# A change to a kernel

A Trainium2 kernel in raw Bass for eight cores. Each change is traced through the code before it is run; then its result is given, and at the end why.

## The inputs

From the reference program:

~~~python
kernel_name = 'mk_sandwich_d1_jaxref_1024_231fb4'
def setup_inputs(seed: int = 0):
    np.random.seed(seed)
    _w = jnp.asarray
    def _L0_attn_setup():
        import jax, jax.numpy as jnp
        import numpy as np
        import math
        N_HEAD = 16
        N_KV_HEAD = 4
        WINDOW = 512
        EPS = 1e-06
        def _rotate_half(t):
            t1, t2 = jnp.split(t, 2, axis=-1)
            return jnp.concatenate([-t2, t1], axis=-1)
        def _rope_tables(T, head_dim):
            theta = 1.0 / 10000.0 ** (jnp.arange(0, head_dim, 2, dtype=jnp.float32) / head_dim)
            pos = jnp.arange(T, dtype=jnp.float32)
            freqs = jnp.outer(pos, theta)
            cos = jnp.concatenate([jnp.cos(freqs), jnp.cos(freqs)], axis=-1)
            sin = jnp.concatenate([jnp.sin(freqs), jnp.sin(freqs)], axis=-1)
            return (cos, sin)
        key = jax.random.key(seed)
        k1, k2, k3, k4 = jax.random.split(key, 4)
        B, T, C = (1, 2048, 1024)
        kv_out = 2 * N_KV_HEAD * (C // N_HEAD)
        x = jax.random.normal(k1, (B, T, C), dtype=jnp.float32)
        Wq = jax.random.normal(k2, (C, C), dtype=jnp.float32) * 0.02
        Wkv = jax.random.normal(k3, (kv_out, C), dtype=jnp.float32) * 0.02
        Wproj = jax.random.normal(k4, (C, C), dtype=jnp.float32) * 0.02
        return {'x': x, 'Wq': Wq, 'Wkv': Wkv, 'Wproj': Wproj}
    _L0_attn_in = _L0_attn_setup()
    def _L0_ffn_setup():
        import jax, jax.numpy as jnp
        import numpy as np
        B, S, D = (4, 2048, 1024)
        N_EXPERTS, EXPERT_SIZE = (16, 256)
        WIDTH = N_EXPERTS * EXPERT_SIZE
        key = jax.random.key(seed)
        k_x, k_w1, k_w2, k_g = jax.random.split(key, 4)
        x = jax.random.normal(k_x, (B, S, D), dtype=jnp.float32)
        w1 = jax.random.normal(k_w1, (D, WIDTH), dtype=jnp.float32) / np.sqrt(D).astype(np.float32)
        b1 = jnp.zeros((WIDTH,), dtype=jnp.float32)
        w2 = jax.random.normal(k_w2, (WIDTH, D), dtype=jnp.float32) / np.sqrt(WIDTH).astype(np.float32)
        b2 = jnp.zeros((D,), dtype=jnp.float32)
        return {'x': x, 'w1': w1, 'b1': b1, 'w2': w2, 'b2': b2}
    _L0_ffn_in = _L0_ffn_setup()
    _d = {
        "L0_attn_x": _L0_attn_in["x"],
        "L0_attn_Wq": _L0_attn_in["Wq"],
        "L0_attn_Wkv": _L0_attn_in["Wkv"],
        "L0_attn_Wproj": _L0_attn_in["Wproj"],
        "L0_ffn_w1": _L0_ffn_in["w1"],
        "L0_ffn_b1": _L0_ffn_in["b1"],
        "L0_ffn_w2": _L0_ffn_in["w2"],
        "L0_ffn_b2": _L0_ffn_in["b2"],
    }
    _x0 = _d["L0_attn_x"]
    _d["L0_attn_x"] = jax.random.normal(jax.random.fold_in(jax.random.key(seed), 1), (16, 2048, 1024), dtype=_x0.dtype)
    del _x0
    return _d
~~~

## The kernel

This version passes the check below.

~~~python
import contextlib
import numpy as np
import ml_dtypes
import concourse.bass as bass
import concourse.mybir as mybir
from concourse.bass_utils import run_bass_kernel_spmd
F32 = mybir.dt.float32
BF16 = mybir.dt.bfloat16
AF = mybir.ActivationFunctionType
OP = mybir.AluOpType
AX = mybir.AxisListType
NCORES = 8
SEQS = 2
T = 2048
D = 1024
NT = T // 128
H = 16
KVH = 4
HD = 64
WIN = 512
DFF = 4096
MFF = DFF // 128
LNEPS = 1e-5
QKEPS = 1e-6
PERM = [0, 4, 1, 5, 2, 6, 3, 7, 8, 12, 9, 13, 10, 14, 11, 15]
NTILES = SEQS * NT
NSUPER = NTILES // 4
QK = D + 256
POSITIONS = 10
F_POS = (1, 2, 3, 4, 5, 6, 8, 9)
F_LAG = 6
W2_SLOT = 10
NF = NTILES * 8
def chunks_of(i):
    t = i % NT
    n = min(t, 4) + 1
    back = [0] + ([n - 1] if n > 1 else []) + list(range(1, n - 1))
    return [i - b for b in back]
def steps_of(i):
    return 2 * len(chunks_of(i)) if i < NTILES else 0
STEP0 = [sum(steps_of(j) for j in range(i)) for i in range(NTILES + 1)]
def step_at(i, p):
    n = len(chunks_of(i)) if i < NTILES else 0
    return p // 5 * n + p % 5 if p % 5 < n else None
def is_masked(i, s):
    c = s % len(chunks_of(i))
    return c == 0 or (c == 1 and i % NT >= 4)
def half_end(k):
    i = k // 2
    return STEP0[i] + (steps_of(i) // 2) * (k % 2 + 1)
TILE_OF = [i for i in range(NTILES) for _ in range(steps_of(i))]
FIRST = [s % len(chunks_of(i)) == 0 for i in range(NTILES) for s in range(steps_of(i))]
VALUES_AT = [POSITIONS * i + p + (2 if p % 5 == 0 else 1)
             for i in range(NTILES) for p in range(POSITIONS) if step_at(i, p) is not None]
ENDED_AT = {VALUES_AT[half_end(k) - 1] + 1: k for k in range(2 * NTILES)}
MASKS = [0]
for _i in range(NTILES):
    for _s in range(steps_of(_i)):
        MASKS.append(MASKS[-1] + int(is_masked(_i, _s)))
SEMS = (
    "d_c", "d_cs", "d_wkv", "d_wq", "d_wp", "d_w1", "d_w2", "d_w2b", "d_b2",
    "d_xa0", "d_xa1", "d_xr0", "d_xr1", "d_xr2", "d_x1w0", "d_x1w1", "d_x1w2", "d_h0", "d_h1",
    "d_hb0", "d_hb1", "d_x10", "d_x11", "d_x12", "d_o0", "d_o1",
    "p_t1", "p_kv", "p_q", "p_t2", "p_s", "p_av", "p_pj", "p_t3", "p_f", "p_ff",
    "a_sq", "a_qn", "a_exp", "a_r", "a_f", "a_ln1", "a_ln2", "a_ln3", "a_ln4",
    "v_const", "v_ln1", "v_ln2", "v_ln3", "v_ln4", "v_t1", "v_ss", "v_qkn", "v_rope", "v_t2",
    "v_mask", "v_y", "v_pj", "v_t3", "v_z", "v_out",
    "g_ln1", "g_x1", "g_ln3",
)
def build_nc():
    nc = bass.Bass("TRN2", target_bir_lowering=False)
    x_d = nc.dram_tensor("x", [NTILES, 128, D], F32, kind="ExternalInput").ap()
    wq_d = nc.dram_tensor("wq", [128, 8192], F32, kind="ExternalInput").ap()
    wkv_d = nc.dram_tensor("wkv", [128, 4096], F32, kind="ExternalInput").ap()
    wp_d = nc.dram_tensor("wp", [128, 8192], F32, kind="ExternalInput").ap()
    w1_d = nc.dram_tensor("w1", [128, 32768], F32, kind="ExternalInput").ap()
    w2_d = nc.dram_tensor("w2", [128, 32768], F32, kind="ExternalInput").ap()
    b1_d = nc.dram_tensor("b1f", [128, MFF], F32, kind="ExternalInput").ap()
    b2_d = nc.dram_tensor("b2bc", [128, D], F32, kind="ExternalInput").ap()
    cos_d = nc.dram_tensor("cost", [128, NT * HD], F32, kind="ExternalInput").ap()
    sin_d = nc.dram_tensor("sint", [128, NT * HD], F32, kind="ExternalInput").ap()
    ident_d = nc.dram_tensor("ident", [128, 128], BF16, kind="ExternalInput").ap()
    masks_d = nc.dram_tensor("masks", [128, 256], BF16, kind="ExternalInput").ap()
    x1_d = nc.dram_tensor("x1s", [NTILES, 128, D], F32, kind="Internal").ap()
    w2b_d = nc.dram_tensor("w2b", [128, 32768], BF16, kind="Internal").ap()
    h_d = nc.dram_tensor("hs", [NSUPER, 128, MFF * 512], BF16, kind="Internal").ap()
    y_d = nc.dram_tensor("y", [NTILES, 128, D], F32, kind="ExternalOutput").ap()
    with contextlib.ExitStack() as ctx:
        first = contextlib.ExitStack()
        def sb(name, shape, dt, stack=ctx):
            return stack.enter_context(nc.sbuf_tensor("sb_" + name, shape, dt))
        def ps(name, shape):
            return ctx.enter_context(nc.psum_tensor(name, shape, F32))
        w1 = sb("w1", [128, 32768], BF16)
        hst = [sb(f"hst{p}", [128, 2048], BF16) for p in range(2)]
        ln3T = [sb(f"ln3T{p}", [128, 4096], BF16) for p in range(2)]
        xr = [sb(f"xr{p}", [128, D], F32) for p in range(3)]
        ln3 = sb("ln3", [128, D], BF16)
        b1f = sb("b1f", [128, MFF], F32)
        st = sb("st", [128, 160], F32)
        ident = sb("ident", [128, 128], BF16)
        epsc = sb("epsc", [128, 1], F32)
        wkv = sb("wkv", [128, 4096], BF16, first)
        wq = sb("wq", [128, 8192], BF16, first)
        cost = sb("cost", [128, NT * HD], BF16, first)
        sint = sb("sint", [128, NT * HD], BF16, first)
        sq = sb("sq", [128, QK], BF16, first)
        qn = sb("qn", [128, QK], BF16, first)
        qs = sb("qs", [128, QK], BF16, first)
        qr = sb("qr", [128, QK], BF16, first)
        wp = sb("wp", [128, 8192], BF16, first)
        xa = [sb(f"xa{p}", [128, D], F32, first) for p in range(2)]
        ln1 = sb("ln1", [128, D], BF16, first)
        lnT = sb("lnT", [128, D], BF16, first)
        qT = [sb(f"qT{p}", [128, D], BF16, first) for p in range(2)]
        KT = sb("KT", [128, 6 * 256], BF16, first)
        VR = sb("VR", [128, 6 * 512], BF16, first)
        E = [sb(f"E{p}", [128, 1024], BF16, first) for p in range(4)]
        rs = [sb(f"rs{p}", [128, 512], F32, first) for p in range(2)]
        yT = [sb(f"yT{p}", [128, D], BF16, first) for p in range(2)]
        masks = sb("masks", [128, 256], BF16, first)
        first.close()
        w2 = sb("w2", [128, 32768], BF16)
        hb0 = sb("hb0", [128, MFF * 512], BF16)
        hb = [hb0[:, :], w1[:, 0:16384]]
        after = w1[:, 16384:32768].bitcast(F32)
        x1r = [after[:, p * D:(p + 1) * D] for p in range(3)]
        z = [after[:, (3 + p) * D:(4 + p) * D] for p in range(2)]
        b2r = after[:, 5 * D:6 * D]
        SS = ps("SS", [128, 1024])
        YS = ps("YS", [128, 1024])
        DK = ps("DK", [128, 512])
        DQ0 = ps("DQ0", [128, 512])
        DQ1 = ps("DQ1", [128, 512])
        FB = ps("FB", [128, 512])
        t12 = DQ1[:, :].bitcast(BF16)
        t3 = FB[:, :].bitcast(BF16)
        S = {s: ctx.enter_context(nc.semaphore(s)) for s in SEMS}
        def stats(ln, i):
            base = 48 * (ln - 1) + 16 * (i % 2) if ln < 4 else 16 * (i % 2)
            return (st[:, base:base + 6], st[:, base + 6:base + 12], st[:, base:base + 12],
                    st[:, base + 12:base + 14], st[:, base + 14:base + 15], st[:, base + 15:base + 16])
        ss = st[:, 140:160]
        heads = lambda ap, g: ap.rearrange("p (g w) -> p g w", g=g)
        def f_of(i, p):
            if i < F_LAG or p not in F_POS:
                return None
            return 8 * (i - F_LAG) + F_POS.index(p)
        def groups_until(i, p):
            return 8 * (i - F_LAG) + sum(q < p for q in F_POS) if i >= F_LAG else 0
        F_TWO = 8 * (NTILES - F_LAG)
        def f_bank(f):
            return DQ1 if f >= F_TWO and f % 2 == 1 else FB
        def sync_program(e):
            def load_xa(j):
                if j >= 2:
                    e.wait_ge(S["g_ln1"], j - 1)
                e.dma_start(out=xa[j % 2][:], in_=x_d[j]).then_inc(S[f"d_xa{j % 2}"], 16)
            def load_xr(j):
                if j >= 3:
                    e.wait_ge(S["g_ln3"], j - 2)
                    e.wait_ge(S[f"d_x1w{j % 3}"], 16 * (j // 3))
                e.dma_start(out=xr[j % 3][:], in_=x_d[j]).then_inc(S[f"d_xr{j % 3}"], 16)
            def store_x1(j):
                e.wait_ge(S["g_x1"], j + 1)
                e.dma_start(out=x1_d[j], in_=xr[j % 3][:]).then_inc(S[f"d_x1w{j % 3}"], 16)
            def spill_h(b):
                e.wait_ge(S["a_f"], 4 * b + 4)
                sup, part = b // 8, b % 8
                e.dma_start(out=h_d[sup, :, part * 2048:(part + 1) * 2048],
                            in_=hst[b % 2][:]).then_inc(S[f"d_h{b % 2}"], 16)
            load_xa(0)
            load_xa(1)
            for i in range(NTILES + F_LAG):
                if i + 2 < NTILES:
                    load_xa(i + 2)
                if i < NTILES:
                    load_xr(i)
                if i >= F_LAG:
                    spill_h(2 * (i - F_LAG))
                if 1 <= i <= NTILES:
                    store_x1(i - 1)
                if i >= F_LAG:
                    spill_h(2 * (i - F_LAG) + 1)
            def load_x1(j):
                if j >= 3:
                    e.wait_ge(S["v_out"], j - 2)
                e.dma_start(out=x1r[j % 3], in_=x1_d[j]).then_inc(S[f"d_x1{j % 3}"], 16)
            for p in range(3):
                e.wait_ge(S[f"d_x1w{p}"], 16 * ((NTILES + 2 - p) // 3))
            e.wait_ge(S["p_f"], NF)
            e.dma_start(out=b2r, in_=b2_d).then_inc(S["d_b2"], 16)
            for j in range(3):
                load_x1(j)
            for j in range(NTILES):
                e.wait_ge(S["v_out"], j + 1)
                e.dma_start(out=y_d[j], in_=z[j % 2]).then_inc(S[f"d_o{j % 2}"], 16)
                if j + 3 < NTILES:
                    load_x1(j + 3)
            for p in range(2):
                e.wait_ge(S[f"d_o{p}"], 16 * (NTILES // 2))
        def pool_program(e):
            def w1_part(i):
                e.dma_start(out=w1[:, i * 8192:(i + 1) * 8192],
                            in_=w1_d[:, i * 8192:(i + 1) * 8192]).then_inc(S["d_w1"], 16)
            def w2_cast(i):
                e.dma_start(out=w2b_d[:, i * 4096:(i + 1) * 4096],
                            in_=w2_d[:, i * 4096:(i + 1) * 4096]).then_inc(S["d_w2b"], 16)
            def w2_part(i):
                e.dma_start(out=w2[:, i * 8192:(i + 1) * 8192],
                            in_=w2b_d[:, i * 8192:(i + 1) * 8192]).then_inc(S["d_w2"], 16)
            def ln1_out(j):
                _, _, _, _, rstd, nm = stats(1, j)
                e.wait_ge(S["a_ln1"], j + 1)
                if j >= 1:
                    e.wait_ge(S["p_t1"], j)
                e.tensor_scalar(ln1[:], xa[j % 2][:], nm, rstd, OP.add, OP.mult).then_inc(S["g_ln1"], 1)
            def x1_add(j):
                _, _, _, _, _, nm = stats(2, j)
                e.wait_ge(S["v_pj"], 2 * j + 2)
                e.tensor_scalar(xr[j % 3][:], xr[j % 3][:], nm, 1.0, OP.add, OP.mult).then_inc(S["g_x1"], 1)
            def ln3_out(j):
                _, _, _, _, rstd, nm = stats(3, j)
                e.wait_ge(S["a_ln3"], j + 1)
                if j >= 1:
                    e.wait_ge(S["p_t3"], j)
                e.tensor_scalar(ln3[:], xr[j % 3][:], nm, rstd, OP.add, OP.mult).then_inc(S["g_ln3"], 1)
            e.dma_start(out=ident[:], in_=ident_d).then_inc(S["d_c"], 16)
            e.dma_start(out=masks[:], in_=masks_d).then_inc(S["d_c"], 16)
            e.dma_start(out=b1f[:], in_=b1_d).then_inc(S["d_c"], 16)
            e.dma_start(out=wkv[:], in_=wkv_d).then_inc(S["d_wkv"], 16)
            e.dma_start(out=wq[:], in_=wq_d).then_inc(S["d_wq"], 16)
            e.dma_start(out=cost[:], in_=cos_d).then_inc(S["d_cs"], 16)
            e.dma_start(out=sint[:], in_=sin_d).then_inc(S["d_cs"], 16)
            ln1_out(0)
            e.dma_start(out=wp[:], in_=wp_d).then_inc(S["d_wp"], 16)
            ln1_out(1)
            for i in range(4):
                w1_part(i)
            for i in range(NTILES + 1):
                if i + 2 < NTILES:
                    ln1_out(i + 2)
                if W2_SLOT <= i < W2_SLOT + 8:
                    w2_cast(i - W2_SLOT)
                if i == NTILES - 1:
                    e.wait_ge(S["p_q"], 2 * NTILES)
                    e.wait_ge(S["p_t2"], 2 * NTILES)
                    e.wait_ge(S["d_w2b"], 128)
                    w2_part(0)
                    w2_part(1)
                if 1 <= i <= NTILES:
                    x1_add(i - 1)
                    ln3_out(i - 1)
                if i == NTILES:
                    e.wait_ge(S["p_pj"], 2 * NTILES)
                    w2_part(2)
                    w2_part(3)
            def load_h(b):
                sup_done = 16 * (4 * (b + 1))
                e.wait_ge(S["d_h0"], sup_done)
                e.wait_ge(S["d_h1"], sup_done)
                if b == 1:
                    e.wait_ge(S["p_f"], NF)
                if b >= 2:
                    e.wait_ge(S["p_ff"], 8 * (b - 1))
                e.dma_start(out=hb[b % 2], in_=h_d[b]).then_inc(S[f"d_hb{b % 2}"], 16)
            for b in range(NSUPER):
                load_h(b)
            e.wait_ge(S["d_hb1"], 16 * (NSUPER // 2))
        def pe_program(e):
            def t1(j):
                e.wait_ge(S["g_ln1"], j + 1)
                if j >= 1:
                    e.wait_ge(S["v_t2"], 2 * j)
                for c in range(8):
                    ins = e.transpose(t12[:, c * 128:(c + 1) * 128], ln1[:, c * 128:(c + 1) * 128], ident[:])
                ins.then_inc(S["p_t1"], 1)
            def kv(j):
                e.wait_ge(S["v_t1"], j + 1)
                if j >= 3:
                    e.wait_ge(S["v_pj"], 2 * (j - 2) - 1)
                for c in range(8):
                    ins = e.matmul(DK[:, :], lnT[:, c * 128:(c + 1) * 128], wkv[:, c * 512:(c + 1) * 512],
                                   start=(c == 0), stop=(c == 7))
                ins.then_inc(S["p_kv"], 1)
            def q(j, half):
                if half == 0 and j >= 3:
                    e.wait_ge(S["v_pj"], 2 * (j - 2))
                bank = (DQ0, DQ1)[half]
                for c in range(8):
                    off = c * 1024 + half * 512
                    ins = e.matmul(bank[:, :], lnT[:, c * 128:(c + 1) * 128], wq[:, off:off + 512],
                                   start=(c == 0), stop=(c == 7))
                ins.then_inc(S["p_q"], 1)
            def t2(j, part):
                if part == 0:
                    e.wait_ge(S["v_rope"], j + 1)
                    cols = (0, 1, 2, 3, 8, 9)
                else:
                    e.wait_ge(S["v_t2"], 2 * j + 1)
                    cols = (4, 5, 6, 7)
                for n, c in enumerate(cols):
                    ins = e.transpose(t12[:, n * 128:(n + 1) * 128], qr[:, c * 128:(c + 1) * 128], ident[:])
                ins.then_inc(S["p_t2"], 1)
            def scores(i, s):
                ch = chunks_of(i)
                half, j = s // len(ch), ch[s % len(ch)]
                n = STEP0[i] + s
                e.wait_ge(S["v_t2"], 2 * i + 1 + half)
                if n > 0:
                    e.wait_ge(S["a_exp"], n)
                for h in range(2):
                    ins = e.matmul(SS[:, h * 512:(h + 1) * 512],
                                   KT[h * 64:(h + 1) * 64, (j % 6) * 256 + half * 128:(j % 6) * 256 + half * 128 + 128],
                                   qT[i % 2][h * 64:(h + 1) * 64, half * 512:(half + 1) * 512],
                                   start=True, stop=True)
                ins.then_inc(S["p_s"], 1)
            def attend(n):
                i = TILE_OF[n]
                s = n - STEP0[i]
                ch = chunks_of(i)
                half, c = s // len(ch), s % len(ch)
                j = ch[c]
                if is_masked(i, s):
                    e.wait_ge(S["v_mask"], MASKS[n + 1])
                else:
                    e.wait_ge(S["a_exp"], n + 1)
                if c == 0 and 2 * i + half > 0:
                    e.wait_ge(S["v_y"], 2 * i + half)
                for h in range(2):
                    o = (j % 6) * 512 + (2 * half + h) * 128
                    ins = e.matmul(YS[:, h * 512:(h + 1) * 512], VR[:, o:o + 128],
                                   E[n % 4][:, h * 512:(h + 1) * 512],
                                   start=(c == 0), stop=(c == len(ch) - 1))
                ins.then_inc(S["p_av"], 1)
            def proj(j, half):
                if half == 0:
                    e.wait_ge(S["v_y"], 2 * j + 2)
                if j == 0 and half == 0:
                    e.wait_ge(S["d_wp"], 16)
                e.wait_ge(S["v_qkn"], 3 * min(j + 3, NTILES) - 2 + half)
                bank = (DK, DQ0)[half]
                for c in range(8):
                    off = c * 1024 + half * 512
                    ins = e.matmul(bank[:, :], yT[j % 2][:, c * 128:(c + 1) * 128], wp[:, off:off + 512],
                                   start=(c == 0), stop=(c == 7))
                ins.then_inc(S["p_pj"], 1)
            def t3_out(j, groups):
                e.wait_ge(S["g_ln3"], j + 1)
                if groups > 0:
                    e.wait_ge(S["a_f"], groups)
                for c in range(8):
                    ins = e.transpose(t3[:, c * 128:(c + 1) * 128], ln3[:, c * 128:(c + 1) * 128], ident[:])
                ins.then_inc(S["p_t3"], 1)
            def ffn1(f, turned):
                sup, m = f // 32, f % 32
                if f == 0:
                    e.wait_ge(S["d_w1"], 64)
                e.wait_ge(S["v_t3"], turned)
                if f == F_TWO + 1:
                    e.wait_ge(S["v_t2"], 2 * NTILES)
                if f > 0:
                    e.wait_ge(S["a_f"], f if f <= F_TWO else f - 1)
                for c in range(8):
                    off = (c * 8 + m // 4) * 512 + (m % 4) * 128
                    ins = e.matmul(f_bank(f)[:, :], w1[:, off:off + 128], ln3T[sup % 2][:, c * 512:(c + 1) * 512],
                                   start=(c == 0), stop=(c == 7))
                ins.then_inc(S["p_f"], 1)
            def piece(i, p):
                j = i + 1
                if j < NTILES:
                    if p == 0:
                        t1(j)
                    if p == 1:
                        kv(j)
                    if p in (2, 3):
                        q(j, p - 2)
                if p == 7 and 2 <= i <= NTILES + 1:
                    t3_out(i - 2, groups_until(i, p))
                if p in (5, 6) and 1 <= i <= NTILES:
                    proj(i - 1, p - 5)
                if p in (7, 9) and j < NTILES:
                    t2(j, (p - 7) // 2)
                f = f_of(i, p)
                if f is not None:
                    ffn1(f, max(min(i - 1 if p >= 7 else i - 2, NTILES), 0))
            e.wait_ge(S["d_c"], 48)
            e.wait_ge(S["d_wkv"], 16)
            t1(0)
            kv(0)
            e.wait_ge(S["d_wq"], 16)
            q(0, 0)
            q(0, 1)
            e.wait_ge(S["v_const"], 1)
            t2(0, 0)
            t2(0, 1)
            n = 0
            for i in range(NTILES + F_LAG):
                for p in range(POSITIONS):
                    s = step_at(i, p)
                    if s is not None:
                        scores(i, s)
                    piece(i, p)
                    while n < len(VALUES_AT) and VALUES_AT[n] == POSITIONS * i + p:
                        attend(n)
                        n += 1
            e.wait_ge(S["d_w2"], 64)
            for j in range(NTILES):
                b = j // 4
                e.wait_ge(S[f"d_hb{b % 2}"], 16 * (b // 2 + 1))
                for half in range(2):
                    if j >= 2:
                        e.wait_ge(S["v_z"], 2 * (j - 2) + half + 1)
                    bank = (SS, YS)[j % 2][:, half * 512:(half + 1) * 512]
                    for m in range(MFF):
                        off = m * 1024 + half * 512
                        ins = e.matmul(bank, hb[b % 2][:, m * 512 + (j % 4) * 128:m * 512 + (j % 4) * 128 + 128],
                                       w2[:, off:off + 512], start=(m == 0), stop=(m == MFF - 1))
                    ins.then_inc(S["p_ff"], 1)
        def act_program(e):
            def rstd_of(ln, j):
                _, _, _, mv, rstd, _ = stats(ln, j)
                e.wait_ge(S[f"v_ln{ln}"], j + 1)
                e.activation(rstd, mv[:, 1:2], AF.Ln, bias=epsc[:])
                e.drain()
                e.activation(rstd, rstd, AF.Exp, scale=-0.5).then_inc(S[f"a_ln{ln}"], 1)
            def squares(j, part):
                if part == 0:
                    e.wait_ge(S["p_kv"], j + 1)
                    if j >= 1:
                        e.wait_ge(S["v_ss"], 3 * j)
                    bank, lo, n = DK, D, 256
                else:
                    e.wait_ge(S["p_q"], 2 * j + part)
                    bank, lo, n = (DQ0, DQ1)[part - 1], (part - 1) * 512, 512
                e.activation(sq[:, lo:lo + n], bank[:, 0:n], AF.Square).then_inc(S["a_sq"], 1)
            def norms(j):
                e.wait_ge(S["v_ss"], 3 * j + 3)
                e.activation(ss, ss, AF.Ln)
                e.drain()
                e.activation(ss, ss, AF.Exp, scale=0.5).then_inc(S["a_qn"], 1)
            def exps(i, s):
                n = STEP0[i] + s
                e.wait_ge(S["p_s"], n + 1)
                if n >= 4:
                    e.wait_ge(S["p_av"], n - 3)
                e.activation(E[n % 4][:, :], SS[:, :], AF.Exp, scale=0.125).then_inc(S["a_exp"], 1)
            def recips(k):
                e.wait_ge(S["p_av"], half_end(k))
                if k >= 2:
                    e.wait_ge(S["v_y"], k - 1)
                e.activation(rs[k % 2][0:64, :], YS[64:128, 0:512], AF.Ln)
                e.activation(rs[k % 2][64:128, :], YS[0:64, 512:1024], AF.Ln)
                e.drain()
                e.activation(rs[k % 2][:], rs[k % 2][:], AF.Exp, scale=-1.0).then_inc(S["a_r"], 1)
            def relu(f):
                b = f // 4
                m = f % 32
                e.wait_ge(S["p_f"], f + 1)
                if f % 4 == 0 and b >= 2:
                    e.wait_ge(S[f"d_h{b % 2}"], 16 * (b // 2))
                e.activation(hst[b % 2][:, (f % 4) * 512:(f % 4) * 512 + 512], f_bank(f)[:, :], AF.Relu,
                             bias=b1f[:, m:m + 1]).then_inc(S["a_f"], 1)
            def piece(i, p):
                j = i + 1
                if j < NTILES:
                    if p in (1, 2, 3):
                        squares(j, p - 1)
                    if p == 4:
                        norms(j)
                if p == 3 and i + 2 < NTILES:
                    rstd_of(1, i + 2)
                if p == 7 and 1 <= i <= NTILES:
                    rstd_of(2, i - 1)
                f = f_of(i, p)
                if f is not None:
                    relu(f)
                if p == 9 and 1 <= i <= NTILES:
                    rstd_of(3, i - 1)
            e.wait_ge(S["v_const"], 1)
            rstd_of(1, 0)
            rstd_of(1, 1)
            for part in range(3):
                squares(0, part)
            norms(0)
            e.wait_ge(S["d_c"], 48)
            for i in range(NTILES + F_LAG):
                for p in range(POSITIONS):
                    s = step_at(i, p)
                    if s is not None:
                        exps(i, s)
                    if POSITIONS * i + p in ENDED_AT:
                        recips(ENDED_AT[POSITIONS * i + p])
                    piece(i, p)
            for j in range(NTILES):
                rstd_of(4, j)
        def dve_program(e):
            def ln_stats(ln, j, src):
                lo, hi, both, mv, _, nm = stats(ln, j)
                e.bn_stats(lo, src[:, 0:512])
                e.bn_stats(hi, src[:, 512:1024])
                e.drain()
                e.bn_aggr(mv, both)
                e.drain()
                e.tensor_scalar(nm, mv[:, 0:1], -1.0, None, OP.mult).then_inc(S[f"v_ln{ln}"], 1)
            def ln1_stats(j):
                e.wait_ge(S[f"d_xa{j % 2}"], 16 * (j // 2 + 1))
                if j >= 2:
                    e.wait_ge(S["g_ln1"], j - 1)
                ln_stats(1, j, xa[j % 2])
            def ln3_stats(j):
                e.wait_ge(S["g_x1"], j + 1)
                if j >= 2:
                    e.wait_ge(S["g_ln3"], j - 1)
                ln_stats(3, j, xr[j % 3])
            def t1_out(j):
                e.wait_ge(S["p_t1"], j + 1)
                e.tensor_copy(lnT[:, :], t12[:, :]).then_inc(S["v_t1"], 1)
            def values(j):
                e.wait_ge(S["a_sq"], 3 * j + 1)
                e.wait_ge(S["p_kv"], j + 1)
                slot = VR[:, (j % 6) * 512:(j % 6) * 512 + 512].rearrange("p (u w) -> p u w", u=2)
                vals = DK[:, 256:512].rearrange("p (u w) -> p u w", u=2)
                e.tensor_copy(slot[:, :, 0:64], vals[:, :, 0:64])
                e.tensor_copy(slot[:, :, 192:256], vals[:, :, 64:128])
            def sums(j, part):
                e.wait_ge(S["a_sq"], 3 * j + part + 1)
                if part == 0 and j >= 1:
                    e.wait_ge(S["a_qn"], j)
                lo, n, col, g = ((D, 256, 16, 4), (0, 512, 0, 8), (512, 512, 8, 8))[part]
                e.tensor_reduce(ss[:, col:col + g], heads(sq[:, lo:lo + n], g), AX.X,
                                OP.add).then_inc(S["v_ss"], 1)
            def normalise(j):
                e.wait_ge(S["a_qn"], j + 1)
                e.tensor_scalar(ss, ss, QKEPS, None, OP.add)
                e.drain()
                e.reciprocal(ss, ss)
                e.drain()
                for bank, lo, n, col, g in ((DK, D, 256, 16, 4), (DQ0, 0, 512, 0, 8), (DQ1, 512, 512, 8, 8)):
                    e.tensor_tensor(heads(qn[:, lo:lo + n], g), heads(bank[:, 0:n], g),
                                    ss[:, col:col + g].unsqueeze(2).broadcast_to((128, g, HD)),
                                    OP.mult).then_inc(S["v_qkn"], 1)
            def rope(j):
                o = (j % NT) * HD
                e.drain()
                if j >= 1:
                    e.wait_ge(S["p_t2"], 2 * j)
                e.tensor_tensor(heads(qr[:], 20), heads(qn[:], 20),
                                cost[:, o:o + HD].unsqueeze(1).broadcast_to((128, 20, HD)), OP.mult)
                e.tensor_tensor(heads(qs[:], 20)[:, :, 0:32], heads(qn[:], 20)[:, :, 32:64],
                                sint[:, o:o + 32].unsqueeze(1).broadcast_to((128, 20, 32)), OP.mult)
                e.tensor_tensor(heads(qs[:], 20)[:, :, 32:64], heads(qn[:], 20)[:, :, 0:32],
                                sint[:, o + 32:o + 64].unsqueeze(1).broadcast_to((128, 20, 32)), OP.mult)
                e.drain()
                e.tensor_add(qr[:], qr[:], qs[:]).then_inc(S["v_rope"], 1)
            def t2_out(j, part):
                e.wait_ge(S["p_t2"], 2 * j + part + 1)
                if part == 0:
                    o = (j % 6) * 256
                    e.tensor_copy(KT[:, o:o + 256], t12[:, 512:768])
                e.tensor_copy(qT[j % 2][:, part * 512:(part + 1) * 512], t12[:, 0:512]).then_inc(S["v_t2"], 1)
            def mask(i, s):
                n = STEP0[i] + s
                which = s % len(chunks_of(i))
                e.wait_ge(S["a_exp"], n + 1)
                e.tensor_tensor(heads(E[n % 4][:], 8), heads(E[n % 4][:], 8),
                                masks[:, which * 128:(which + 1) * 128].unsqueeze(1).broadcast_to((128, 8, 128)),
                                OP.mult).then_inc(S["v_mask"], 1)
            def y_out(k):
                i, half = divmod(k, 2)
                e.wait_ge(S["a_r"], k + 1)
                if i >= 2:
                    e.wait_ge(S["p_pj"], 2 * (i - 1))
                for h in range(2):
                    rows = slice(h * 64, (h + 1) * 64)
                    ins = e.tensor_tensor(yT[i % 2][rows, half * 512:(half + 1) * 512],
                                          YS[rows, h * 512:(h + 1) * 512], rs[k % 2][rows, :], OP.mult)
                ins.then_inc(S["v_y"], 1)
            def pj_stats(j, half):
                lo, hi, both, mv, _, nm = stats(2, j)
                e.wait_ge(S["p_pj"], 2 * j + half + 1)
                if half == 0:
                    if j >= 2:
                        e.wait_ge(S["g_x1"], j - 1)
                    e.bn_stats(lo, DK[:, :])
                else:
                    e.bn_stats(hi, DQ0[:, :])
                    e.drain()
                    e.bn_aggr(mv, both).then_inc(S["v_ln2"], 1)
            def pj_out(j):
                _, _, _, mv, rstd, nm = stats(2, j)
                e.wait_ge(S["a_ln2"], j + 1)
                e.tensor_scalar(nm, mv[:, 0:1], -1.0, rstd, OP.mult, OP.mult)
                e.wait_ge(S[f"d_xr{j % 3}"], 16 * (j // 3 + 1))
                for half, bank in ((0, DK), (1, DQ0)):
                    part = xr[j % 3][:, half * 512:(half + 1) * 512]
                    e.scalar_tensor_tensor(part, bank[:, :], rstd, part, OP.mult,
                                           OP.add).then_inc(S["v_pj"], 1)
            def t3_out(j):
                e.wait_ge(S["p_t3"], j + 1)
                dst = heads(ln3T[(j // 4) % 2][:], 8)[:, :, (j % 4) * 128:(j % 4) * 128 + 128]
                e.tensor_copy(dst, heads(t3[:, :], 8)).then_inc(S["v_t3"], 1)
            def piece(i, p):
                j = i + 1
                if p == 0 and j < NTILES:
                    t1_out(j)
                if p == 1 and j < NTILES:
                    values(j)
                if p in (1, 2, 3) and j < NTILES:
                    sums(j, p - 1)
                if p == 2 and i + 2 < NTILES:
                    ln1_stats(i + 2)
                if p == 4 and j < NTILES:
                    normalise(j)
                if p == 5 and j < NTILES:
                    rope(j)
                if p in (5, 6) and 1 <= i <= NTILES:
                    pj_stats(i - 1, p - 5)
                if p == 7 and 2 <= i <= NTILES + 1:
                    t3_out(i - 2)
                if p in (7, 9) and j < NTILES:
                    t2_out(j, (p - 7) // 2)
                if p == 7 and 1 <= i <= NTILES:
                    pj_out(i - 1)
                if p == 8 and 1 <= i <= NTILES:
                    ln3_stats(i - 1)
            e.memset(VR[:], 1.0)
            e.memset(epsc[:], LNEPS).then_inc(S["v_const"], 1)
            ln1_stats(0)
            ln1_stats(1)
            t1_out(0)
            values(0)
            for part in range(3):
                sums(0, part)
            normalise(0)
            e.wait_ge(S["d_c"], 48)
            e.wait_ge(S["d_cs"], 32)
            rope(0)
            t2_out(0, 0)
            t2_out(0, 1)
            for i in range(NTILES + 2):
                for p in range(POSITIONS):
                    s = step_at(i, p)
                    masked = s is not None and is_masked(i, s)
                    if masked and p % 5 == 1:
                        mask(i, s)
                    piece(i, p)
                    if masked and p % 5 == 0:
                        mask(i, s)
                    if POSITIONS * i + p in ENDED_AT:
                        y_out(ENDED_AT[POSITIONS * i + p])
            e.wait_ge(S["d_b2"], 16)
            for j in range(NTILES):
                lo, hi, both, mv, rstd, _ = stats(4, j)
                if j >= 2:
                    e.wait_ge(S[f"d_o{j % 2}"], 16 * (j // 2))
                for half, out6 in ((0, lo), (1, hi)):
                    part = z[j % 2][:, half * 512:(half + 1) * 512]
                    e.wait_ge(S["p_ff"], 2 * j + half + 1)
                    e.tensor_tensor(part, (SS, YS)[j % 2][:, half * 512:(half + 1) * 512],
                                    b2r[:, half * 512:(half + 1) * 512], OP.add).then_inc(S["v_z"], 1)
                    e.drain()
                    e.bn_stats(out6, part)
                e.drain()
                e.bn_aggr(mv, both).then_inc(S["v_ln4"], 1)
                e.wait_ge(S["a_ln4"], j + 1)
                e.tensor_scalar(z[j % 2], z[j % 2], mv[:, 0:1], rstd, OP.subtract, OP.mult)
                e.drain()
                e.wait_ge(S[f"d_x1{j % 3}"], 16 * (j // 3 + 1))
                e.tensor_tensor(z[j % 2], z[j % 2], x1r[j % 3], OP.add).then_inc(S["v_out"], 1)
        with nc.Block() as block:
            block.sync(sync_program)
            block.tensor(pe_program)
            block.scalar(act_program)
            block.vector(dve_program)
            block.gpsimd(pool_program)
    return nc
def _host_prep(Wq, Wkv, Wproj, w1, b1, w2, b2, nt=NT):
    f32 = np.float32
    wqT = np.ascontiguousarray(Wq.T).astype(f32, copy=False)
    wqT = wqT.reshape(D, H, HD)[:, PERM, :].reshape(D, D)
    wq_l = np.ascontiguousarray(wqT.reshape(8, 128, D).transpose(1, 0, 2).reshape(128, 8192))
    wkvT = np.ascontiguousarray(Wkv.T).astype(f32, copy=False)
    wkv_l = np.ascontiguousarray(wkvT.reshape(8, 128, 512).transpose(1, 0, 2).reshape(128, 4096))
    wpT = np.ascontiguousarray(Wproj.T).astype(f32, copy=False)
    wpT = wpT.reshape(H, HD, D)[PERM, :, :].reshape(D, D)
    wp_l = np.ascontiguousarray(wpT.reshape(8, 128, D).transpose(1, 0, 2).reshape(128, 8192))
    w1_l = np.ascontiguousarray(
        w1.reshape(8, 128, 8, 512).transpose(1, 0, 2, 3).reshape(128, 32768))
    w2_l = np.ascontiguousarray(
        w2.reshape(MFF, 128, D).transpose(1, 0, 2).reshape(128, 32768))
    b1_l = np.ascontiguousarray(b1.reshape(MFF, 128).T)
    b2_l = np.ascontiguousarray(np.broadcast_to(b2[None, :], (128, D)))
    theta = (1.0 / 10000.0 ** (np.arange(0, HD, 2, dtype=f32) / HD)).astype(f32)
    pos = np.arange(nt * 128, dtype=f32)
    freqs = np.outer(pos, theta).astype(f32)
    cosv = np.cos(freqs)
    sinv = np.sin(freqs)
    cos_full = np.concatenate([cosv, cosv], axis=1)
    sin_s = np.concatenate([-sinv, sinv], axis=1)
    cos_l = np.ascontiguousarray(
        cos_full.reshape(nt, 128, HD).transpose(1, 0, 2).reshape(128, nt * HD)).astype(f32)
    sin_l = np.ascontiguousarray(
        sin_s.reshape(nt, 128, HD).transpose(1, 0, 2).reshape(128, nt * HD)).astype(f32)
    ident = np.eye(128, dtype=ml_dtypes.bfloat16)
    k = np.arange(128)[:, None]
    q = np.arange(128)[None, :]
    masks = np.concatenate([k <= q, k > q], axis=1).astype(ml_dtypes.bfloat16)
    return dict(wq=wq_l, wkv=wkv_l, wp=wp_l, w1=w1_l, w2=w2_l, b1f=b1_l, b2bc=b2_l,
                cost=cos_l, sint=sin_l, ident=ident, masks=masks)
def kernel(L0_attn_x, L0_attn_Wq, L0_attn_Wkv, L0_attn_Wproj,
           L0_ffn_w1, L0_ffn_b1, L0_ffn_w2, L0_ffn_b2):
    x = np.ascontiguousarray(np.asarray(L0_attn_x, dtype=np.float32))
    B = x.shape[0]
    common = _host_prep(np.asarray(L0_attn_Wq, np.float32),
                        np.asarray(L0_attn_Wkv, np.float32),
                        np.asarray(L0_attn_Wproj, np.float32),
                        np.asarray(L0_ffn_w1, np.float32),
                        np.asarray(L0_ffn_b1, np.float32),
                        np.asarray(L0_ffn_w2, np.float32),
                        np.asarray(L0_ffn_b2, np.float32))
    nc = build_nc()
    in_maps = []
    for c in range(NCORES):
        m = dict(common)
        m["x"] = np.ascontiguousarray(x[c * SEQS:(c + 1) * SEQS]).reshape(NTILES, 128, D)
        in_maps.append(m)
    res = run_bass_kernel_spmd(nc, in_maps, core_ids=list(range(NCORES)))
    out = np.concatenate([r["y"] for r in res.results], axis=0)
    return out.reshape(B, T, D)
~~~

## The check

Each version is built for the chip and then run in the instruction-level simulator with its race detector on. The run must end, and the outputs must be finite and agree with the reference within bounds. A version can fail by a data race, a semaphore race, a deadlock, NaN or inf, wrong values, a read of memory that it has not written, or a refusal by the build. The simulator fills memory that was never written with NaN and refuses most reads of bytes that still belong to an earlier tile.

## Change 1, to the kernel above

~~~diff
--- before.py
+++ after.py
@@ -29,6 +29,9 @@
 POSITIONS = 10
 F_POS = (1, 2, 3, 4, 5, 6, 8, 9)
 F_LAG = 6
+F_EARLY = {4: (0, 4, 7, 8, 9), 5: (0, 4, 7, 8, 9), 6: (0, 4, 7, 8, 9), 7: (0, 4, 7, 8, 9),
+           8: (0, 2, 4, 7, 8, 9), 9: (0, 2, 4, 7, 8, 9)}
+F_EARLY_AT = [(i, p) for i in sorted(F_EARLY) for p in F_EARLY[i]]
 W2_SLOT = 10
 NF = NTILES * 8
 def chunks_of(i):
@@ -143,11 +146,15 @@
         ss = st[:, 140:160]
         heads = lambda ap, g: ap.rearrange("p (g w) -> p g w", g=g)
         def f_of(i, p):
-            if i < F_LAG or p not in F_POS:
+            if (i, p) in F_EARLY_AT:
+                return F_EARLY_AT.index((i, p))
+            if i < F_LAG + 4 or p not in F_POS:
                 return None
             return 8 * (i - F_LAG) + F_POS.index(p)
         def groups_until(i, p):
-            return 8 * (i - F_LAG) + sum(q < p for q in F_POS) if i >= F_LAG else 0
+            if i < F_LAG + 4:
+                return sum(at < (i, p) for at in F_EARLY_AT)
+            return 8 * (i - F_LAG) + sum(q < p for q in F_POS)
         F_TWO = 8 * (NTILES - F_LAG)
         def f_bank(f):
             return DQ1 if f >= F_TWO and f % 2 == 1 else FB
@@ -167,8 +174,14 @@
             def spill_h(b):
                 e.wait_ge(S["a_f"], 4 * b + 4)
                 sup, part = b // 8, b % 8
-                e.dma_start(out=h_d[sup, :, part * 2048:(part + 1) * 2048],
-                            in_=hst[b % 2][:]).then_inc(S[f"d_h{b % 2}"], 16)
+                if sup == 0:
+                    half, part = b // 4, b % 4
+                    dst = h_d[0].rearrange("p (m t) -> p m t", m=MFF)
+                    e.dma_start(out=dst[:, part * 8:part * 8 + 8, half * 256:half * 256 + 256],
+                                in_=hst[b % 2][:].rearrange("p (m t) -> p m t", m=8)).then_inc(S[f"d_h{b % 2}"], 16)
+                else:
+                    e.dma_start(out=h_d[sup, :, part * 2048:(part + 1) * 2048],
+                                in_=hst[b % 2][:]).then_inc(S[f"d_h{b % 2}"], 16)
             load_xa(0)
             load_xa(1)
             for i in range(NTILES + F_LAG):
@@ -176,11 +189,15 @@
                     load_xa(i + 2)
                 if i < NTILES:
                     load_xr(i)
-                if i >= F_LAG:
+                if i >= F_LAG + 4:
                     spill_h(2 * (i - F_LAG))
+                else:
+                    for f in range(sum(at < (i, 0) for at in F_EARLY_AT), sum(at < (i + 1, 0) for at in F_EARLY_AT)):
+                        if f % 4 == 3:
+                            spill_h(f // 4)
                 if 1 <= i <= NTILES:
                     store_x1(i - 1)
-                if i >= F_LAG:
+                if i >= F_LAG + 4:
                     spill_h(2 * (i - F_LAG) + 1)
             def load_x1(j):
                 if j >= 3:
@@ -352,19 +369,28 @@
                 for c in range(8):
                     ins = e.transpose(t3[:, c * 128:(c + 1) * 128], ln3[:, c * 128:(c + 1) * 128], ident[:])
                 ins.then_inc(S["p_t3"], 1)
-            def ffn1(f, turned):
+            def ffn1(f):
                 sup, m = f // 32, f % 32
                 if f == 0:
                     e.wait_ge(S["d_w1"], 64)
-                e.wait_ge(S["v_t3"], turned)
+                e.wait_ge(S["v_t3"], 4 * (sup + 1) if f >= 32 else 2 * (f // 16 + 1))
                 if f == F_TWO + 1:
                     e.wait_ge(S["v_t2"], 2 * NTILES)
                 if f > 0:
                     e.wait_ge(S["a_f"], f if f <= F_TWO else f - 1)
-                for c in range(8):
-                    off = (c * 8 + m // 4) * 512 + (m % 4) * 128
-                    ins = e.matmul(f_bank(f)[:, :], w1[:, off:off + 128], ln3T[sup % 2][:, c * 512:(c + 1) * 512],
-                                   start=(c == 0), stop=(c == 7))
+                if f < 32:
+                    for u in range(2):
+                        m = 2 * (f % 16) + u
+                        for c in range(8):
+                            off = (c * 8 + m // 4) * 512 + (m % 4) * 128
+                            o = c * 512 + f // 16 * 256
+                            ins = e.matmul(FB[:, u * 256:u * 256 + 256], w1[:, off:off + 128],
+                                           ln3T[0][:, o:o + 256], start=(c == 0), stop=(c == 7))
+                else:
+                    for c in range(8):
+                        off = (c * 8 + m // 4) * 512 + (m % 4) * 128
+                        ins = e.matmul(f_bank(f)[:, :], w1[:, off:off + 128], ln3T[sup % 2][:, c * 512:(c + 1) * 512],
+                                       start=(c == 0), stop=(c == 7))
                 ins.then_inc(S["p_f"], 1)
             def piece(i, p):
                 j = i + 1
@@ -383,7 +409,7 @@
                     t2(j, (p - 7) // 2)
                 f = f_of(i, p)
                 if f is not None:
-                    ffn1(f, max(min(i - 1 if p >= 7 else i - 2, NTILES), 0))
+                    ffn1(f)
             e.wait_ge(S["d_c"], 48)
             e.wait_ge(S["d_wkv"], 16)
             t1(0)
@@ -459,8 +485,15 @@
                 e.wait_ge(S["p_f"], f + 1)
                 if f % 4 == 0 and b >= 2:
                     e.wait_ge(S[f"d_h{b % 2}"], 16 * (b // 2))
-                e.activation(hst[b % 2][:, (f % 4) * 512:(f % 4) * 512 + 512], f_bank(f)[:, :], AF.Relu,
-                             bias=b1f[:, m:m + 1]).then_inc(S["a_f"], 1)
+                o = (f % 4) * 512
+                if f < 32:
+                    for u in range(2):
+                        m = 2 * (f % 16) + u
+                        ins = e.activation(hst[b % 2][:, o + u * 256:o + u * 256 + 256], FB[:, u * 256:u * 256 + 256],
+                                           AF.Relu, bias=b1f[:, m:m + 1])
+                else:
+                    ins = e.activation(hst[b % 2][:, o:o + 512], f_bank(f)[:, :], AF.Relu, bias=b1f[:, m:m + 1])
+                ins.then_inc(S["a_f"], 1)
             def piece(i, p):
                 j = i + 1
                 if j < NTILES:
~~~

### Trace

1. The diff, hunk by hunk.
 - `F_EARLY` and `F_EARLY_AT`: a list of (i, p) places for the first 32 FFN groups.
 - `f_of` and `groups_until`: use that list below i = 10.
 - `spill_h`: for super-tile 0, a strided DRAM destination in `h_d[0]`; semaphores `d_h0` and `d_h1`.
 - Sync loop: spills before i = 10 follow the list.
 - `ffn1`: loses `turned`; new `v_t3` wait values. For f < 32 two 256-column matmul groups go into the halves of `FB`.
 - PE `piece`: call without `turned`.
 - `relu`: two 256-column activations for f < 32.

2. Count the groups. Rows 4 to 7 have five places each (20) and rows 8 and 9 have six each (12), 32 in all. So i=4 has f 0-4, i=5 has 5-9, i=6 has 10-14, i=7 has 15-19, i=8 has 20-25, i=9 has 26-31. At i=10 the formula gives 8*4 = 32. The last is i=37, p=9: 8*31+7 = 255 = NF-1. No number is missing or repeated.

3. Does every group find its inputs in `ln3T`? PE's `t3_out(j)` runs at i = j+2, p = 7. For f=0 at (4,0) the wait is `2 * (f // 16 + 1)` = 2, tiles 0 and 1, transposed at i=2 and i=3. For f=16 at (7,4) it is 4; tile 3 was transposed at (5,7). For f=32 at (10,1) it is 8; tile 7 at (9,7). For f=224 at (34,1) it is 32; tile 31 at (33,7), and DVE's loop reaches i=33. Each value is reachable from earlier work, and each covers the columns read: `o = c * 512 + f // 16 * 256` takes tokens 0-255 or 256-511.

4. Is `ln3T[0]` overwritten while super-tile 0 is still being read? Tile 8 is its next writer, after `p_t3` reaches 9, raised by transposes at (10,7). Group 31 was issued at (9,9), and the Trainium skill's TensorE page says MATMULs complete in program order. That closes the reuse.

5. Two accumulation groups in `FB`. The u=1 group's `start` clears the written-bits of the whole bank, but the u=0 group has already issued its eighth matmul and accumulates no further. Data is kept, as the Trainium skill's PSUM page says only bits are cleared. `p_f` is raised by the last matmul, so both halves are complete when `relu(f)` reads. No value is lost.

6. Layout of the spill. `hst` position (f%4)*512 + u*256 equals 256 times local m, with m = 2*(f%16)+u. Block b holds f = 4b..4b+3, so eight m values starting at 8*(b%4), and half b//4. The destination `part * 8` and `half * 256` match, 8*256 = 2048 elements per partition. Blocks are disjoint, and `load_h(0)` waits for 64 on both semaphores, four blocks each. Correct.

7. Sync order. Spills are: i=4 block 0; i=5 block 1; i=6 block 2; i=7 blocks 3 and 4; i=8 block 5; i=9 blocks 6 and 7; i=10 block 8. `relu(8)` waits `d_h0` at 16, from block 0, whose spill needs only `a_f` 4. At i=7 the wait for `a_f` 20 stands before `store_x1(6)`. Group 19 at (7,9) needs nothing that this store or the later `load_xa(10)` supplies (`ln1_stats(10)` is at (8,2)). No cycle appears.

8. `FB` is also `t3`: PE transposes `ln3` into it and DVE copies it out. Two hazards need waits. First, transposes over a group not yet read by ACT: `t3_out(2, groups_until(4, 7))` counts places before (4,7), namely (4,0) and (4,4), so it waits `a_f` 2. At (8,7) the count is 23, at (10,7) it is 32+6 = 38. Those close.

9. Second: does a group's matmul wait until DVE has copied the transposes out of `FB`? The removed argument was `max(min(i - 1 if p >= 7 else i - 2, NTILES), 0)`, giving 3 at (4,7): exactly the count after `t3_out(2)`. The new line gives 2 for f=2, the group at (4,7). So follow PE at that place. `piece(4, 7)` runs `t3_out(2, 2)`, writing all of `FB` and raising `p_t3` to 3; then `t2(5, 0)`, waiting `v_rope` 6; then `ffn1(2)`, waiting `v_t3` 2 (met since i=3) and `a_f` 2 (already waited by the transposes). It then writes `FB[:, 0:256]`.

10. Might another wait cover it? DVE's copy is `t3_out(2)` in its `piece(4, 7)`: `e.wait_ge(S["p_t3"], j + 1)`, then `tensor_copy(dst, heads(t3[:, :], 8))` with `v_t3` going to 3. `v_rope` 6 comes from `rope(5)` at DVE (4,5), earlier than that copy on DVE's queue, so it says nothing of it. `a_f` 2 comes from ACT's `relu(1)` at (4,4), before these transposes. The score at (4,7) is issued before the transposes. The attends come after `ffn1`. Nothing that PE waits on between its transposes and its matmul depends on the copy of tile 2.

11. The accesses overlap: the same bank, all 128 partitions, the same bytes. `FB` is read by DVE as bf16 across 2 KiB and written by PE in the first KiB, then the second. The copy starts only after `p_t3` is 3, and PE has only one `t2` of six transposes before its matmuls. The Trainium skill's PSUM page makes a TensorE write against a VectorE read in one bank and quadrant a collision that hardware does not arbitrate.

12. Other places. At (5,7), f=7 waits 2 though tile 3 needs 4. At (6,7) f=12 also waits 2 against 5. At (10,8), f=37 waits 8 where the copy of tile 8 needs 9. So the missing order recurs through the steady phase. ACT's `relu` needs no separate fault: it waits `p_f`.

13. Weighing. Numbering, layout, reuse of `ln3T`, spills and slot waits all hold, and no cycle was found. The one fault is the lost `v_t3` order protecting `FB` between DVE's copy and the next group; it is first met at i=4, p=7, and no path of waits orders the pair. Wrong or NaN values could only follow from that race. The forecast is a data race on the PSUM bank `FB`.

Verdict before the run: it fails with a data race (chance of passing: 4 in 100).

### Result

The version failed with a data race.

~~~text
PsumBankConflict: PSUM bank conflict (core 0): DVE READ(FB) and the earlier PE WRITE(FB) both use PSUM bank 7, partitions 0-31, and nothing orders them: the earlier instruction is PE instruction #490 and engine DVE is only synchronized with PE instructions through #468.
Prior Instruction I-1162 :  PE Matmult out=[dt.float32@FB_set+256:[[512, 128], [1, 256]]] in=[dt.bfloat16@sb_ln3T0_set+3584:[[4096, 128], [1, 256]], dt.bfloat16@sb_w1_set+29312:[[32768, 128], [1, 128]]] start_tensor_calc=False stop_tensor_calc=True tile_size=(128, 128) tile_position=(0, 0)  update:S[p_f]++1
Current Instruction I-13062 : DVE TensorCopy out=[dt.bfloat16@sb_ln3T0_set+256:[[4096, 128], [512, 8], [1, 128]]] in=[dt.bfloat16@FB_set:[[1024, 128], [1, 1024]]]  update:S[v_t3]++1
~~~

## Trying a fix

Step 9 found it. The matmul's offsets 3584 and 29312 give c=7, m=5, so f=2, u=1; the TensorCopy's +256 is tile 2, from `t3_out(2)`. PE #490 precedes that copy unordered. Restoring `turned` orders every group after the copy, including step 12's places.

~~~diff
--- before.py
+++ after.py
@@ -370,9 +370,9 @@
                     ins = e.transpose(t3[:, c * 128:(c + 1) * 128], ln3[:, c * 128:(c + 1) * 128], ident[:])
                 ins.then_inc(S["p_t3"], 1)
-            def ffn1(f):
+            def ffn1(f, turned):
                 sup, m = f // 32, f % 32
                 if f == 0:
                     e.wait_ge(S["d_w1"], 64)
-                e.wait_ge(S["v_t3"], 4 * (sup + 1) if f >= 32 else 2 * (f // 16 + 1))
+                e.wait_ge(S["v_t3"], turned)
                 if f == F_TWO + 1:
                     e.wait_ge(S["v_t2"], 2 * NTILES)
@@ -410,5 +410,5 @@
                 f = f_of(i, p)
                 if f is not None:
-                    ffn1(f)
+                    ffn1(f, max(min(i - 1 if p >= 7 else i - 2, NTILES), 0))
             e.wait_ge(S["d_c"], 48)
             e.wait_ge(S["d_wkv"], 16)
~~~

At (4,7) the wait becomes 3, so DVE has emptied `FB`. The counts also cover the inputs: 2 at (4,0), 5 at (7,4), 8 at (10,1). DVE copies before its `t2_out` in the same piece and needs only `p_t3`, so no cycle appears. What remains is a fault hidden so far, in the strided spill or the two halves of `FB`; steps 5 to 7 hold, so passing is likely. Chance of passing: 93 in 100.

The patched version passed the check.

The run confirms that the restored `turned` counts satisfy the check, though nothing was run on a chip. This cures the fault: each group writes `FB` only after the latest copy out of `t3`. The order is needed, and only overlap that was unsafe is given up. The early places, the 256-column groups and the strided spill all stay; they passed together, so no hunk is proven alone. The code shows no other place to mend.

## Why change 1 failed

The deciding rule is that a wait must cover the buffer an instruction writes as well as the data it reads. `turned` did both before the change, since `FB` is `t3` under another name. A TensorE write and a VectorE read of one bank and quadrant are not arbitrated, as step 11 says. A chip could raise a collision error and return wrong reads, or lose a tile's values to a matmul's earlier write.

The trace in hindsight. The forecast was right. Steps 9 and 10 decided it: the count of 2 where 3 was needed, and no other wait ordering tile 2's copy. Step 12 gives one wrong number: "At (10,8), f=37 waits 8" should be f=38, since `F_POS.index(8)` is 6 and 32 + 6 = 38; f=37 sits at (10,6). The wait of 8 against 9 is right. Step 7's list leaves out block 9, which `spill_h` also stores at i=10, after `store_x1(9)`; its conclusion does not change. The failing run settles the pair at (4,7) and did not reach the later recurrences in step 12. The patched version has none of those, because every group waits on `turned`.

To carry over. When a wait's value is recomputed from the data an instruction reads, check whether the old value also protected the buffer it writes, above all where a PSUM bank has a second name, as `FB` has in `t3`.
